# A change to a kernel

A Trainium2 kernel in raw Bass. Each change is traced through the code before it is run; then its result is given, and at the end why.

## The inputs

From the reference program:

~~~python
kernel_name = 'mk_macaron_d2_jaxref_r8_36fe85'
~~~

The reference program's inputs, by name, type and shape:

~~~text
L0_attn_x: float32 [8, 256, 128]
L0_attn_Wq: float32 [128, 128]
L0_attn_bq: float32 [128]
L0_attn_Wk: float32 [128, 128]
L0_attn_bk: float32 [128]
L0_attn_Wv: float32 [128, 128]
L0_attn_bv: float32 [128]
L0_attn_Wo: float32 [128, 128]
L0_attn_bo: float32 [128]
L0_attn_Wd: float32 [64, 64]
L0_attn_bd: float32 [64]
L0_attn_Wg: float32 [64, 128]
L0_attn_bg: float32 [64]
L0_attn_Wgp: float32 [128, 64]
L0_attn_bgp: float32 [128]
L0_ffn_gate_w: float32 [128, 8]
L0_ffn_dense_1_w: float32 [8, 512, 128]
L0_ffn_dense_1_b: float32 [8, 512]
L0_ffn_dense_2_w: float32 [8, 128, 256]
L0_ffn_dense_2_b: float32 [8, 128]
L1_attn_source_embedding: float32 [256, 128]
L1_attn_value_embedding: float32 [256, 128]
L1_attn_Wq: float32 [128, 1024]
L1_attn_bq: float32 [1024]
L1_attn_Wk: float32 [128, 1024]
L1_attn_bk: float32 [1024]
L1_attn_Wv: float32 [128, 1024]
L1_attn_bv: float32 [1024]
L1_attn_Wo: float32 [1024, 128]
L1_attn_bo: float32 [128]
L1_attn_ln_g: float32 [128]
L1_attn_ln_b: float32 [128]
L1_ffn_W1: float32 [8, 256, 128]
L1_ffn_b1: float32 [8, 256]
L1_ffn_W2: float32 [8, 128, 256]
L1_ffn_b2: float32 [8, 128]
L1_ffn_Wg: float32 [8, 128]
L1_ffn_bg: float32 [8]
~~~

## The kernel

This version passes the check below. Parts that the changes do not touch are left out, as marked.

~~~python
from contextlib import ExitStack
import numpy as np
import concourse.bass as bass
from concourse import mybir
P = 128
F32 = mybir.dt.float32
BF16 = mybir.dt.bfloat16
U32 = mybir.dt.uint32
ALU = mybir.AluOpType
ACT = mybir.ActivationFunctionType
B, S, D = 8, 256, 128
T = B * S
NT = T // P
CT = 4
CN = CT * P
NC = NT // CT
E = 8
# ... lines 18 to 43 left out
class Chain:
    def __init__(self, eng, sem, base, met):
        self.eng, self.sem, self.base, self.n, self.met = eng, sem, base, 0, met
    def __call__(self, ins):
        self.n += 1
        ins.then_inc(self.sem, 1)
        alone(self.eng, self.sem, self.base + self.n, self.met)
# ... lines 51 to 60 left out
def build(nc, packed, packed_b, x_in, out):
    ctx = ExitStack()
    with ctx:
# ... lines 64 to 91 left out
        small = {n: sb(n, c) for n, c in dict(lg=CT * E, mx=CT * 8, dif=CT, th=CT, idf=2 * CT, pw=2 * CT,
# ... lines 93 to 108 left out
        class Moe:
            def __init__(self, kind, x_ready, sems, before, taken_over=lambda which, e: None):
                self.x_ready = x_ready
                self.taken_over = taken_over
                self.base = before * NC
# ... lines 114 to 117 left out
            PREP_LINKS = 12
            def dve_norm(self, e, c):
                g = self.base + c
# ... lines 121 to 125 left out
                i.then_inc(self.ev["st"], 1)
                alone(e, self.ev["st"], g + 1, s_const)
                for t in range(CT):
                    i = e.bn_aggr(mv[:, 2 * t:2 * t + 2], stats[:, 6 * t:6 * t + 6])
                i.then_inc(self.ev["mv"], 1)
            def pool_rstd(self, e, c):
                g = self.base + c
                alone(e, self.ev["mv"], g + 1, s_const)
                e.tensor_scalar(rstd[:, CT:2 * CT], mv[:, 1:2 * CT:2], LN_EPS, None, ALU.add).then_inc(self.ev["ve"], 1)
                wait(e, self.ev["ve"], g + 1)
                e.tensor_tensor(rstd[:, 0:CT], rstd[:, CT:2 * CT], mhalf[:, 0:CT], ALU.pow).then_inc(self.ev["rstd"], 1)
            def dve_xn(self, e, c):
                g = self.base + c
                wait(e, self.ev["rstd"], g + 1)
                wait(e, self.ev["T"], g)
                for t in range(CT):
                    i = e.tensor_scalar(xn[:, t * P:t * P + P], x[:, bass.ds(c * CN + t * P, P)],
                                        mv[:, 2 * t:2 * t + 1], rstd[:, t:t + 1], ALU.subtract, ALU.mult)
                i.then_inc(self.ev["xn"], 1)
            def pe_T(self, e, c):
                g = self.base + c
                wait(e, self.ev["xn"], g + 1)
                if isinstance(c, int) and c == 0:
                    self.taken_over("pe", e)
                for t in range(CT):
                    i = e.transpose(bank[0][:, t * P:t * P + P], xn[:, t * P:t * P + P], cst("ident"))
                i.then_inc(self.ev["T"], 1)
            def act_xnT(self, e, c):
                g = self.base + c
                wait(e, self.ev["T"], g + 1)
                e.activation(xnT[:, bass.ds(c * CN, CN)], bank[0][:, :], ACT.Copy).then_inc(self.ev["xnT"], 1)
            def pe_LT(self, e, c):
                g = self.base + c
                wait(e, self.ev["xnT"], g + 1)
                e.matmul(bank[0][0:E, :], cst(self.k + "_gw"), xnT[:, bass.ds(c * CN, CN)],
                         start=True, stop=True).then_inc(self.ev["LT"], 1)
            def act_lgT(self, e, c):
                g = self.base + c
                wait(e, self.ev["LT"], g + 1)
                bias = cst(self.k + "_gb", rows=slice(0, E))
                e.activation(lgT[:, :], bank[0][0:E, :], ACT.Identity, bias=bias).then_inc(self.ev["lgT"], 1)
            def pe_LG(self, e, c):
                g = self.base + c
                alone(e, self.ev["lgT"], g + 1, s_const)
                for t in range(CT):
                    i = e.transpose(bank[0][:, t * E:t * E + E], lgT[:, t * P:t * P + P],
                                    cst("ident", 0, E, slice(0, E)))
                i.then_inc(self.ev["LG"], 1)
            def dve_top2(self, e, c):
                g = self.base + c
                m = small
                ch = self.ch = Chain(e, self.ev["dv"], g * self.PREP_LINKS, s_const)
                wait(e, self.ev["LG"], g + 1)
                ch(e.tensor_copy(m["lg"][:, :], bank[0][:, 0:CT * E]))
                for t in range(CT):
                    i = e.max(m["mx"][:, 8 * t:8 * t + 8], m["lg"][:, E * t:E * t + E])
                ch(i)
                mx = m["mx"][:, :].rearrange("p (t k) -> p t k", k=8)
                e.tensor_tensor(m["dif"][:, :], mx[:, :, 0], mx[:, :, 1], ALU.subtract).then_inc(self.ev["dif"], 1)
                for t in range(CT):
                    i = e.max_index(midx[:, 8 * t:8 * t + 8], m["mx"][:, 8 * t:8 * t + 8], m["lg"][:, E * t:E * t + E])
                ch(i)
            def act_th(self, e, c):
                g = self.base + c
                wait(e, self.ev["dif"], g + 1)
                e.activation(small["th"][:, :], small["dif"][:, :], ACT.Tanh, scale=0.5).then_inc(self.ev["th"], 1)
            def dve_comb(self, e, c):
                g = self.base + c
                m, ch = small, self.ch
                ids = midx[:, :].rearrange("p (t k) -> p t k", k=8)
                for k in range(2):
                    i = e.tensor_copy(m["idf"][:, k * CT:k * CT + CT], ids[:, :, k])
                ch(i)
                wait(e, self.ev["th"], g + 1)
                e.tensor_scalar(m["pw"][:, 0:CT], m["th"][:, :], 0.5, 0.5, ALU.mult, ALU.add)
                e.tensor_scalar(m["pw"][:, CT:2 * CT], m["th"][:, :], -0.5, 0.5, ALU.mult, ALU.add)
                def bc(a):
                    return a.unsqueeze(2).to_broadcast([P, 2 * CT, E])
                def wide(a):
                    return a.rearrange("p (k e) -> p k e", e=E)
# ... lines 206 to 211 stand in the diff
                wait(e, self.ev["CT"], g)
                ch(e.tensor_copy(part[:, :, 0, :], f))
                ch(e.tensor_tensor(r, f, part[:, :, 0, :], ALU.subtract))
                ch(e.tensor_copy(part[:, :, 1, :], r))
                ch(e.tensor_tensor(r, r, part[:, :, 1, :], ALU.subtract))
                ch(e.tensor_copy(part[:, :, 2, :], r))
                e.sem_inc(self.ev["c3"], 1)
                assert ch.n == self.PREP_LINKS, ch.n
            def pe_CT(self, e, c):
                g = self.base + c
                wait(e, self.ev["c3"], g + 1)
                to = bank[0][:, :].bitcast(BF16)
                for t in range(CT):
                    i = e.transpose(to[0:PARTS * E, t * P:t * P + P], comb3[:, t * PARTS * E:(t + 1) * PARTS * E],
                                    cst("identb"))
                i.then_inc(self.ev["CT"], 1)
            def act_cT(self, e, c):
                g = self.base + c
                wait(e, self.ev["CT"], g + 1)
# ... lines 231 to 237 stand in the diff
            def hooks(self, which, e, u, c, nxt):
                if self.beside:
                    self.beside(which, e, u)
                if nxt is not None and u in self.HOOKS[which]:
                    self.HOOKS[which][u](self, e, nxt)
            def first(self, which, e, pos):
                if pos in self.HOOKS[which]:
                    self.HOOKS[which][pos](self, e, 0)
            def before(self, c, u, k):
                return (self.base + c) * 2 * E + (u - k if u < AHEAD else max(u - k, 0))
            def pe_first(self, e, c, u):
                g = self.base + c
                if u == 0:
                    wait(e, self.ev["xnT"], g + 1)
                wait(e, self.ev["s2"] if self.glu else self.ev["sg"], self.before(c, u, 1))
                xc = xnT[:, bass.ds(c * CN, CN)]
                if self.glu:
                    if u % 4 == 0:
                        e.wait_ge(s_w[u // 4], 16)
                    for s in range(2):
                        w = (u % 4 * 2 + s) * P
                        i = e.matmul(bank[4 + 2 * s + u % 2][:, :], cst(f"m0_w1{u // 4}", w, w + P), xc, start=True, stop=True)
                else:
                    i = e.matmul(bank[4 + u % 2][:, :], cst("m1_w1", u * P, u * P + P), xc, start=True, stop=True)
                i.then_inc(self.ev["h"], 1)
            def pe_comb(self, e, c, x_):
                if x_ == 0:
                    alone(e, self.ev["cT"], self.base + c + 1, s_const)
                alone(e, self.ev["s2"], self.before(c, 2 * x_, 2), s_const)
                e.matmul(bank[2 + x_ % 2][:, :], cst("sel", x_ * P, x_ * P + P, slice(0, PARTS * E)),
                         combT[:, bass.ds(c * CN, CN)], start=True, stop=True).then_inc(self.ev["cb"], 1)
            def pe_second(self, e, c, u):
                g = self.base + c
                if u == 0:
                    alone(e, self.ev["ye"], g, s_const)
                    for k in range(PARTS):
                        e.matmul(bank[1][:, :], b2p[self.k][:, k * D:k * D + D], combT[:, bass.ds(c * CN, CN)],
                                 start=k == 0, stop=False)
                wait(e, self.hbuf, g * 2 * E + u + 1)
                w2 = cst(f"m0_w2{u // 4}", u % 4 * D, u % 4 * D + D) if self.glu else cst("m1_w2", u * D, u * D + D)
                e.matmul(bank[1][:, :], w2, hb[:, (u % 4) * CN:(u % 4 + 1) * CN],
                         start=False, stop=u == 2 * E - 1).then_inc(self.ev["y"], 1)
            def act_unit(self, e, c, u):
                wait(e, self.ev["h"], (self.base + c) * 2 * E + u + 1)
                wait(e, self.ev["s2"], self.before(c, u, 1))
                o = sg[:, (u % 2) * CN:(u % 2 + 1) * CN]
                if self.glu:
                    i = e.activation(o, bank[4 + u % 2][:, :], ACT.Silu, bias=b1s[:, u:u + 1], scale=ALPHA)
                else:
                    i = e.activation(o, bank[4 + u % 2][:, :], ACT.Relu, bias=cst("m1_b1", u, u + 1))
                i.then_inc(self.ev["sg"], 1)
            def dve_h(self, e, c, u, ahead=True):
                wait(e, self.ev["s2"], (self.base + c) * 2 * E + u + 1)
                wait(e, self.ev["y"], self.before(c, u, 3) if ahead else (self.base + c) * 2 * E)
                e.scalar_tensor_tensor(out=hb[:, (u % 4) * CN:(u % 4 + 1) * CN], in0=vb[:, (u % 2) * CN:(u % 2 + 1) * CN],
                                       scalar=1.0 - LIMIT, in1=s2b[:, (u % 2) * CN:(u % 2 + 1) * CN],
                                       op0=ALU.max, op1=ALU.mult).then_inc(self.hbuf, 1)
            def dve_unit(self, e, c, u, last):
                U, q = (self.base + c) * 2 * E, slice((u % 2) * CN, (u % 2 + 1) * CN)
                cb = bank[2 + u // 2 % 2][:, :]
                if self.glu:
                    wait(e, self.hbuf, self.before(c, u, 1))
                    wait(e, self.ev["h"], U + u + 1)
                    e.tensor_scalar(vb[:, q], bank[6 + u % 2][:, :], b1v[:, u:u + 1], LIMIT + 1.0, ALU.add, ALU.min)
                wait(e, self.ev["sg"], U + u + 1)
                if u % 2 == 0:
                    wait(e, self.ev["cb"], (self.base + c) * E + u // 2 + 1)
                if self.glu:
                    e.scalar_tensor_tensor(out=s2b[:, q], in0=sg[:, q], scalar=SILU_MAX, in1=cb,
                                           op0=ALU.min, op1=ALU.mult).then_inc(self.ev["s2"], 1)
                    if last is not None:
                        self.dve_h(e, *last)
                else:
                    wait(e, self.ev["y"], self.before(c, u, 3))
                    e.tensor_tensor(hb[:, (u % 4) * CN:(u % 4 + 1) * CN], sg[:, q], cb, ALU.mult).then_inc(self.ev["s2"], 1)
            def rotated(self, c, nxt):
                own = [(c, u) for u in range(AHEAD, 2 * E)]
                return own + ([(nxt, u) for u in range(AHEAD)] if nxt is not None else [None] * AHEAD)
            def start(self, which, e):
                if which == "pe":
# ... lines 318 to 329 left out
            def pe_chunk(self, e, c, nxt):
                g = self.base + c
                second = [(c, u) for u in range(1, 2 * E)] + [(nxt, 0)]
                for n, at in enumerate(self.rotated(c, nxt)):
                    if at is not None:
                        self.pe_both(e, *at)
                    if self.beside:
                        self.beside("pe", e, n - 0.5)
# ... lines 338 to 346 left out
            def act_chunk(self, e, c, nxt):
                g = self.base + c
                for n, at in enumerate(self.rotated(c, nxt)):
# ... lines 350 to 353 left out
                    if self.beside:
                        self.beside("act", e, n - 0.5)
# ... lines 356 to 358 left out
            def dve_chunk(self, e, c, nxt):
                g = self.base + c
                last = (c, AHEAD - 1, False)
                for n, at in enumerate(self.rotated(c, nxt)):
# ... lines 363 to 366 left out
                    if self.beside:
                        self.beside("dve", e, n + 0.5)
# ... lines 369 to 374 left out
            def pool_chunk(self, e, c, nxt):
                for u in range(2 * E):
                    self.hooks("pool", e, u, c, nxt)
                    if self.beside:
                        self.beside("pool", e, u + 0.5)
            def run(self, which, e, start, ahead, bank0_free):
                self.beside, self.bank0_free = None, bank0_free
                start(which, e)
                self.start(which, e)
                chunk = dict(pe=self.pe_chunk, act=self.act_chunk, dve=self.dve_chunk, pool=self.pool_chunk)[which]
                if self is m1a:
                    self.beside = a1.keys
                    chunk(e, 0, 1)
                    self.beside = None
                with e.Fori(1 if self is m1a else 0, NC - 1) as c:
                    chunk(e, c, c + 1)
                self.beside = ahead
                chunk(e, NC - 1, None)
        class Sparse:
# ... lines 394 to 402 left out
            def dve_norm(self, e, b, p):
# ... lines 404 to 411 left out
            def pool_rstd(self, e, b, p):
# ... lines 413 to 416 left out
            def dve_xn(self, e, b, p):
# ... lines 418 to 423 left out
            def pe_T(self, e, b, p):
# ... lines 425 to 429 left out
            def act_xT(self, e, b, p):
# ... lines 431 to 616 left out
            TASKS = dict(
                dve=((0, dve_norm, 1), (1, dve_xn, 1), (6, dve_Ve, 1), (6, dve_mix, -1), (7, dve_x, -1)),
                pool=((0, pool_rstd, 1),),
                pe=((1, pe_T, 1), (2, pe_q, 1), (3, pe_k, 1), (4, pe_V, 1), (6, pe_gp, 1),
                    (3, pe_aT, -1), (4, pe_ds, -1)),
                act=((1, act_xT, 1), (2, act_qe, 1), (3, act_ke, 1), (4, act_th, 1), (3, act_aT, -1)))
# ... lines 623 to 710 left out
        class Cross:
            G = FB // 2
            base = 0
# ... lines 714 to 718 left out
            def dve_norm(self, e, c):
# ... lines 720 to 727 left out
            def pool_rstd(self, e, c):
# ... lines 729 to 732 left out
            def dve_xn(self, e, c):
# ... lines 734 to 740 left out
            def pe_T(self, e, c):
# ... lines 742 to 746 left out
            def act_xT(self, e, c):
# ... lines 748 to 803 left out
            def dve_split(self, e, u):
                ch = Chain(e, self.ev["sp"], u.n * 5, s_const)
# ... lines 806 to 810 left out
                for k in range(PARTS):
                    ch(e.tensor_copy(part[:, :, k, :], r))
                    if k < PARTS - 1:
                        ch(e.tensor_tensor(r, r, part[:, :, k, :], ALU.subtract))
# ... lines 815 to 852 left out
            def act_e(self, e, c, h):
                for t in range(2):
                    wait(e, self.ev["S"], 2 * (c * H1 + h) + t + 1)
                    wait(e, self.ev["PV"], c * H1 + h - 1)
                    e.activation(AT[:, ((h % 2) * 2 + t) * CN:((h % 2) * 2 + t + 1) * CN], bank[2 + t][:, :], ACT.Exp,
                                 scale=DH1 ** -0.5).then_inc(self.ev["e"], 1)
            def pe_PV(self, e, c, h):
                wait(e, self.ev["de"], c * H1 + h - 1)
                if h == 0:
                    wait(e, self.ev["Ve"], 4)
                wait(e, self.ev["e"], 2 * (c * H1 + h) + 2)
                for t in range(2):
                    v = (t * FB + h // 2) * 3 * DH1 + (h % 2) * DH1
                    i = e.matmul(bank[4 + h % 2][:, :], VO[:, v:v + P], AT[:, ((h % 2) * 2 + t) * CN:((h % 2) * 2 + t + 1) * CN],
                                 start=t == 0, stop=t == 1)
                i.then_inc(self.ev["PV"], 1)
            def act_cp(self, e, c, h):
                f = h // 2
                own, other = (slice(0, 64), slice(64, P)) if h % 2 == 0 else (slice(64, P), slice(0, 64))
                q = slice((f % 2) * CN, (f % 2 + 1) * CN)
                wait(e, self.ev["PV"], c * H1 + h + 1)
                wait(e, self.ev["O"], FB * c + f - 1)
                e.activation(denb[own, q], bank[4 + h % 2][other, :], ACT.Copy)
                e.activation(ctxb[own, q], bank[4 + h % 2][own, :], ACT.Copy).then_inc(self.ev["de"], 1)
            def dve_rec(self, e, c, f):
                q = slice((f % 2) * CN, (f % 2 + 1) * CN)
                wait(e, self.ev["de"], c * H1 + 2 * f + 2)
                e.reciprocal(denb[:, q], denb[:, q]).then_inc(self.ev["den"], 1)
            def dve_nrm(self, e, c, f):
                q = slice((f % 2) * CN, (f % 2 + 1) * CN)
                wait(e, self.ev["den"], FB * c + f + 1)
                e.tensor_tensor(ctxb[:, q], ctxb[:, q], denb[:, q], ALU.mult).then_inc(self.ev["nrm"], 1)
            def pe_O(self, e, c, f):
                if f == 0:
                    wait(e, self.ev["z"], c)
                    e.matmul(bank[1][:, :], cst("ones", rows=slice(0, 1)), cst("a1_bo", rows=slice(0, 1)), start=True, stop=False)
                wait(e, self.ev["nrm"], FB * c + f + 1)
                for q in range(CT):
                    i = e.matmul(bank[1][:, q * P:q * P + P], ctxb[:, (f % 2) * CN + q * P:(f % 2) * CN + q * P + P],
                                 cst("a1_wo", f * P, f * P + P), start=False, stop=f == FB - 1 and q == CT - 1)
                i.then_inc(self.ev["O"], 1)
            def dve_tail(self, e, c):
                wait(e, self.ev["O"], FB * c + FB)
                wait(e, self.ev["keep"], c + 1)
                wait(e, self.ev["x"], c)
                e.tensor_tensor(z[:, :], bank[1][:, :], tkeep[:, :], ALU.add).then_inc(self.ev["z"], 1)
                alone(e, self.ev["z"], c + 1, s_const)
                for t in range(CT):
                    i = e.bn_stats(stats2[:, 6 * t:6 * t + 6], z[:, t * P:t * P + P])
                i.then_inc(self.ev["st2"], 1)
                alone(e, self.ev["st2"], c + 1, s_const)
                for t in range(CT):
                    i = e.bn_aggr(mv2[:, 2 * t:2 * t + 2], stats2[:, 6 * t:6 * t + 6])
                i.then_inc(self.ev["mv2"], 1)
            def pool_end(self, e, c):
                zz = z[:, :].rearrange("p (q d) -> p q d", q=CT)
                def row(name):
                    return cst(name).unsqueeze(1).to_broadcast([P, CT, D])
                ch = Chain(e, self.ev["z2"], c * 4, s_const)
                alone(e, self.ev["rstd2"], c + 1, s_const)
                for t in range(CT):
                    i = e.tensor_scalar(z[:, t * P:t * P + P], z[:, t * P:t * P + P], mv2[:, 2 * t:2 * t + 1], rstd2[:, t:t + 1],
                                        ALU.subtract, ALU.mult)
                ch(i)
                ch(e.tensor_tensor(zz, zz, row("a1_g"), ALU.mult))
                ch(e.tensor_tensor(zz, zz, row("a1_b"), ALU.add))
                xc = x[:, bass.ds(c * CN, CN)]
                ch(e.tensor_tensor(xc, xc, z[:, :], ALU.add))
                e.sem_inc(self.ev["x"], 1)
            def pool_keep(self, e, c):
                alone(e, self.ev["xn"], c + 1, s_const)
                alone(e, self.ev["z"], c, s_const)
                e.tensor_copy(tkeep[:, :], xn[:, :]).then_inc(self.ev["keep"], 1)
            def pool_tail(self, e, c):
                alone(e, self.ev["mv2"], c + 1, s_const)
                e.tensor_scalar(rstd2[:, CT:2 * CT], mv2[:, 1:2 * CT:2], LN_EPS2, None, ALU.add).then_inc(self.ev["ve2"], 1)
                wait(e, self.ev["ve2"], c + 1)
                e.tensor_tensor(rstd2[:, 0:CT], rstd2[:, CT:2 * CT], mhalf[:, 0:CT], ALU.pow).then_inc(self.ev["rstd2"], 1)
            UNIT = dict(
                pe=each_block(pe_q, 0) + [(2, pe_ss, 0), (2, pe_ss, 1), (3, pe_ss, 2), (4, pe_ss, 3), (6, pe_rT)] + each_block(pe_rb, 7, 0),
# ... lines 933 to 939 stand in the diff
            def norm(self, which, e, c, k):
                for at, task in self.NORM[which]:
                    if at == k:
                        task(self, e, c)
            def step(self, which, e, c, h, nxt, last=None):
                half, k = h // 8, h % 8
                u = Unit(nxt if half else c, 1 - half) if half == 0 or nxt is not None else None
                def beside(of=slice(None)):
                    if u is not None:
                        self.unit(which, e, u, k, of)
                if which == "pe":
                    if k < 7:
                        self.pe_S(e, c, h + 1)
                        if k < 4:
                            beside(slice(0, 1))
                        self.pe_PV(e, c, h)
                        if h == 1 and last is not None:
                            self.pe_O(e, last, FB - 1)
                        beside(slice(1 if k < 4 else 0, None))
                    else:
                        self.pe_PV(e, c, h)
                        beside(slice(0, 2))
                        if half == 0:
                            self.pe_S(e, c, h + 1)
                        elif nxt is not None:
                            self.pe_S(e, nxt, 0)
                        beside(slice(2, None))
                    if h % 2 == 0 and h > 2:
                        self.pe_O(e, c, h // 2 - 2)
                    elif h == 0 and last is not None:
# ... lines 970 to 983 stand in the diff
                    beside(slice(0, n))
                    if h % 2 == 0 and pair[0] is not None:
                        self.dve_rec(e, *pair)
                    beside(slice(n, None))
                    if h % 2 == 0 and pair[0] is not None:
                        self.dve_nrm(e, *pair)
                    if h == 2 and last is not None:
                        self.dve_tail(e, last)
                else:
                    beside()
                if half == 0 and nxt is not None:
                    self.norm(which, e, nxt, k)
                if half == 1 and nxt is None:
                    self.ahead(which, e, 2 * k)
                    self.ahead(which, e, 2 * k + 1)
            def chunk(self, which, e, c, nxt):
                if which == "pool":
                    self.pool_keep(e, c)
                for h in range(3, H1):
                    self.step(which, e, c, h, nxt)
                if nxt is not None:
                    for h in range(3):
                        self.step(which, e, nxt, h, None, last=c)
                elif which == "pe":
                    self.pe_O(e, c, FB - 2)
                    self.pe_O(e, c, FB - 1)
                elif which == "act":
                    self.act_cp(e, c, H1 - 1)
                elif which == "dve":
                    self.dve_rec(e, c, FB - 1)
                    self.dve_nrm(e, c, FB - 1)
                    self.dve_tail(e, c)
                if which == "pool":
                    self.pool_tail(e, c)
                    self.pool_end(e, c)
            def keys(self, which, e, pos):
                for n in (0, 1) if pos == 0 else (2, 3) if pos == 1 else ():
                    if which == "pe":
                        self.pe_V(e, n)
                    elif which == "dve":
                        self.dve_V(e, n)
                if pos == 1 and which in ("pe", "act"):
                    wait(e, self.ev["Ve"], 4)
                n = int(2 * (pos - 1.5))
                if 0 <= n < 28 and n % 14 % 2 == 0 or n in (13, 27):
                    self.unit(which, e, Unit(None, n // 14), 7 if n % 14 == 13 else n % 14 // 2)
            def first(self, which, e, pos):
                if pos == 0 and which == "dve":
                    wait(e, ms["T"], m1a.base + NC)
                for k in range(8):
                    if pos == k - 3:
                        self.norm(which, e, 0, k)
                    if pos == 3 + 1.5 * k:
                        self.unit(which, e, Unit(0, 0), k)
            def run(self, which, e, start, ahead, bank0_free):
                start(which, e)
                self.ahead = ahead
                if which == "pe":
                    self.pe_S(e, 0, 0)
                for h in range(3):
                    self.step(which, e, 0, h, None)
                with e.Fori(0, NC - 1) as c:
                    self.chunk(which, e, c, c + 1)
                self.chunk(which, e, NC - 1, None)
        kn = sb("kn", FB * S)
        qn = sb("qn", FB * CN)
        exb = sb("exb", 2 * CN)
        rrb, sqb = vb, s2b
        ssb = sb("ssb", CT * FB)
        rib = sb("rib", CT * FB)
        rp3 = sb("rp3", CT * PARTS * FB, BF16)
        rp = sb("rp", CN, BF16, PARTS * FB)
        VO = sb("VO", 2 * FB * 3 * DH1)
        AT = hb
        sS = sb("sS", 4 * 2 * S)
        ctxb, denb = sS[:, 0:2 * CN], sS[:, 2 * CN:4 * CN]
        tkeep = sb("tkeep", CN)
        z = yT
        stats2 = sb("stats2", CT * 6)
        mv2 = sb("mv2", CT * 2)
        rstd2 = sb("rstd2", 2 * CT)
        axT = sb("axT", S)
        xsum = sb("xsum", 1)
        qT = [sb(f"qT{n}", 2 * S) for n in range(2)]
        kT = [sb(f"kT{n}", 2 * S) for n in range(2)]
        V0 = [sb(f"V0{n}", 2 * H0 * (DH0 + 1)) for n in range(2)]
        gsm = sb("gsm", 2, F32, 64)
        bgh = sb("bgh", 1, F32, 64)
        gate = [sb(f"gate{n}", 2) for n in range(2)]
        wk, msk = sg[:, 0:2 * S], vb[:, 0:2 * S]
        m8s = sb("m8s", 4 * 8 * ROUNDS)
        negm = sb("negm", 4)
        eS, pS, pT = hb[:, 0:4 * S], hb[:, 4 * S:8 * S], qn[:, 0:4 * S]
        rden = sb("rden", H0)
        attn, aT, mixt, mix = (s2b[:, n * S:n * S + S] for n in range(4))
        SILU_MAX = float(ALPHA * LIMIT / (1.0 + np.exp(-ALPHA * LIMIT)))
        b1s = sb("b1s", 2 * E)
        b1v = sb("b1v", 2 * E)
        b2p = {k: sb("b2p_" + k, PARTS * D, BF16, PARTS * E) for k in ("m0", "m1")}
        b2r = sb("b2r", D)
        def setup_dve(e):
            ch = Chain(e, s_setup, 0, s_const)
            e.memset(mhalf[:, :], -0.5).then_inc(s_const, 1)
            e.wait_ge(s_ld[0], 16)
            b1 = cst("m0_b1").rearrange("p (u s) -> p u s", s=2)
            e.tensor_scalar(b1s[:, :], b1[:, :, 0], ALPHA, None, ALU.mult)
            ch(e.tensor_scalar(b1v[:, :], b1[:, :, 1], 1.0, None, ALU.add))
            exact_b2(ch, e, "m0", ALPHA)
            e.sem_inc(s_const, 1)
        def exact_b2(ch, e, k, f):
            r = slice(0, PARTS * E)
            p = b2p[k]
            ch(e.tensor_scalar(b2r[r, :], cst(k + "_b2", rows=r), f, None, ALU.mult))
            for n in range(PARTS):
                ch(e.tensor_copy(p[:, n * D:n * D + D], b2r[r, :]))
                if n < PARTS - 1:
                    ch(e.tensor_tensor(b2r[r, :], b2r[r, :], p[:, n * D:n * D + D], ALU.subtract))
        def setup_late(e):
            ch = Chain(e, s_setup, 7, s_const)
            for n in (2, 3, 4):
                e.wait_ge(s_ld[n], 16)
            exact_b2(ch, e, "m1", 1.0)
            for v in V0:
                e.memset(v[:, DH0::DH0 + 1], 1.0)
            e.memset(VO[:, :].rearrange("p (f s d) -> p f s d", s=3, d=DH1)[:, :, 1, :], 1.0)
            ch(e.tensor_scalar(bgh[:, :], cst("a0_bg", rows=slice(0, 64)), 0.5, None, ALU.mult))
            e.sem_inc(s_const, 1)
        def after(stage):
            return lambda e, c: wait(e, stage.ev["x"], stage.base + c + 1)
        ms = events("moe", ("st", "mv", "ve", "rstd", "xn", "T", "xnT", "LT", "lgT", "LG", "dif", "th", "c3",
                                           "CT", "cT", "h", "cb", "sg", "s2", "hb", "y", "ye", "yt", "x", "dv"))
        def a0_done(which, e):
            wait(e, a0.ev["gate"] if which == "pe" else a0.ev["T"], B)
        def a1_done(which, e):
            if which == "pe":
# ... lines 1119 to 1122 left out
        def a0_x_ready(e, b, p):
            if isinstance(b, int) and b == 0:
                wait(e, m0a.ev["x"], m0a.base + 1)
                wait(e, ms["T"], m0a.base + NC)
            else:
                wait(e, m0a.ev["x"], m0a.base + NC)
# ... lines 1129 to 1136 left out
        def run_all(which, e):
            for n, stage in enumerate(stages):
                def start(which, e, n=n):
# ... lines 1140 to 1146 left out
                    elif stage is m1a:
                        wait(e, ms["hb"], stage.base * 2 * E)
                    elif which != "pool":
                        wait(e, stages[n - 1].ev["x"], stages[n - 1].base + NC)
# ... lines 1151 to 1164 left out
        def _(e):
# ... lines 1166 to 1177 left out
            wait(e, last.ev["x"], B if last is a0 else last.base + NC)
# ... lines 1179 to 1277 left out
~~~

## The check

Each version is built for the chip and then run in the instruction-level simulator with its race detector on. The run must end, and the outputs must be finite and agree with the reference within bounds. A version can fail by a data race, a semaphore race, a deadlock, NaN or inf, wrong values, a read of memory that it has not written, or a refusal by the build. The simulator fills memory that was never written with NaN and refuses most reads of bytes that still belong to an earlier tile.

## Change 1, to the kernel above

~~~diff
--- before.py
+++ after.py
@@ -206,6 +206,9 @@
                 ch(e.tensor_tensor(wide(m["eq"][:, :]), wide(cst("iota")), bc(m["idf"][:, :]), ALU.is_equal))
                 ch(e.tensor_tensor(wide(m["eq"][:, :]), wide(m["eq"][:, :]), bc(m["pw"][:, :]), ALU.mult))
                 ch(e.tensor_tensor(m["comb"][:, :], m["eq"][:, 0:CT * E], m["eq"][:, CT * E:], ALU.add))
+            def dve_parts(self, e, c):
+                g = self.base + c
+                m, ch = small, self.ch
                 part = comb3[:, :].rearrange("p (t k e) -> p t k e", k=PARTS, e=E)
                 f = m["comb"][:, :].rearrange("p (t e) -> p t e", e=E)
                 r = m["rest"][:, :].rearrange("p (t e) -> p t e", e=E)
@@ -231,7 +234,7 @@
                 e.activation(combT[:, bass.ds(c * CN, CN)], bank[0][:, :].bitcast(BF16)[0:PARTS * E, 0:CN],
                              ACT.Copy).then_inc(self.ev["cT"], 1)
             HOOKS = dict(
-                dve={0: dve_norm, 1: dve_xn, 6: dve_top2, 8: dve_comb},
+                dve={0: dve_norm, 1: dve_xn, 6: dve_top2, 8: dve_comb, 9: dve_parts},
                 pool={0: pool_rstd},
                 pe={2: pe_T, 4: pe_LT, 5: pe_LG, 11: pe_CT},
                 act={2: act_xnT, 4: act_lgT, 7: act_th, 11: act_cT})
@@ -933,7 +936,7 @@
                 act=[(7, act_rT), (5, act_sse)] + each_block(act_ex, 1) + each_block(act_relu, 0) + each_block(act_sq, 1),
                 dve=[(6, dve_split)] + each_block(dve_elu, 1) + each_block(dve_min, 0) + each_block(dve_qn, 7, 0),
                 pool=[(5, pool_ri)])
-            NORM = dict(pe=[(5, pe_T)], act=[(5, act_xT)], dve=[(3, dve_norm), (4, dve_xn)], pool=[(3, pool_rstd)])
+            NORM = dict(pe=[(5, pe_T)], act=[(6, act_xT)], dve=[(3, dve_norm), (4, dve_xn)], pool=[(3, pool_rstd)])
             def unit(self, which, e, u, k, of=slice(None)):
                 for at, task, *f in [t for t in self.UNIT[which] if t[0] == k][of]:
                     task(self, e, u, *f)
@@ -970,14 +973,11 @@
                         self.pe_O(e, last, FB - 2)
                 elif which == "act":
                     self.act_e(e, c, h)
-                    if k == 5:
-                        beside()
                     if h > 0:
                         self.act_cp(e, c, h - 1)
                     elif last is not None:
                         self.act_cp(e, last, H1 - 1)
-                    if k != 5:
-                        beside()
+                    beside()
                 elif which == "dve":
                     n = 1 if 0 < k < 7 else 0
                     pair = (c, h // 2 - 1) if h > 0 else (last, FB - 1)
~~~

### Trace

1. The hunks in order.
   - Hunk 1 cuts `dve_comb` after `m["comb"]`. A new `dve_parts` takes the bf16 split into `comb3`, the wait on `CT`, the increment of `c3` and the assert.
   - Hunk 2 adds `9: dve_parts` to the DVE hooks.
   - Hunk 3 moves `act_xT` of the Cross norm from k=5 to k=6; `pe_T` stays at 5.
   - Hunk 4 makes ACT always run `act_cp` before `beside()`, where at k=5 `beside()` used to come first.

2. Hunk 1, names and counts. `dve_parts` sets `g`, `m`, `ch`, `part`, `f` and `r` itself, and `ch` is the object stored by `dve_top2`. Links: `dve_top2` gives 3 (copy, max, max_index); `dve_comb` gives 1 for `idf` and 3 for eq, mult and comb, making 7; `dve_parts` gives 5. The total is 12, equal to `PREP_LINKS`. The last `ch` of `dve_comb` waits for `m["comb"]` to complete, so the later read at hook 9 is ordered.

3. Hunk 2, can the later `c3` block anyone? `pe_CT` at PE hook 11 does `wait(e, self.ev["c3"], g + 1)`. DVE reaches hook 9 without needing PE position 11, and `wait(e, self.ev["CT"], g)` needs only the previous chunk's `pe_CT`. In the Cross tail, `self.ahead(which, e, 2 * k)` and `2 * k + 1` cover 0 to 15, so 9 is called. The calls made by the left-out Sparse and start lines are not printed. No fault follows here.

4. Hunk 4 at h=5. ACT runs `act_e(5)`, then `act_cp(4)`, which waits for `PV` of head 4 (PE step 4) and for `O` at `FB*c + 1`. PE issued `pe_O(c, 0)` at h=4. Both come from PE work before step 5, so `act_sse` is merely later. At h=13, `act_cp(12)` has f=6 and needs `O` at `FB*c + 5`; `pe_O(c, 4)` is issued at h=12. The order is legal.

5. Hunk 3 in the steady loop. With half 0, PE runs `pe_T` at k=5 and ACT runs `act_xT` after step 6. ACT step 6 needs `S` for head 6, issued by PE at step 5, and `PV` for head 5, also step 5. The first user of the next chunk's rows is `Unit(nxt, 0)` at h=8, one full step after k=6. A cycle does not form here, whichever of PE's later tasks reuses the transpose bank.

6. Hunk 3 at the other caller of the norm, `first`, which prepares chunk 0 beside the preceding stage:
   `for k in range(8): if pos == k - 3: self.norm(which, e, 0, k)` then `if pos == 3 + 1.5 * k: self.unit(which, e, Unit(0, 0), k)`.
   - Before: DVE norm at pos 0 and xn at pos 1; `pe_T` at pos 2; `act_xT` at pos 2. The unit starts at pos 3.
   - After: `act_xT` has k=6, so pos 3, the very position at which unit step 0 starts.

7. Which goes first on ACT at pos 3? The loop takes k=0 first: `3 == 0 - 3` is false, but `3 == 3 + 1.5 * 0` is true, so `unit(..., Unit(0, 0), 0)` is emitted. The trips k=1 to 5 emit nothing at pos 3. At k=6, `3 == 6 - 3` is true and `act_xT` is emitted. ACT's queue therefore holds unit step 0 ahead of `act_xT`. The Trainium skill gives ScalarE a strict FIFO queue, so the later copy cannot overtake.

8. What is in unit step 0? `UNIT` has `each_block(act_relu, 0)` for ACT and `each_block(pe_q, 0)` for PE, beside `each_block(dve_min, 0)` and `each_block(act_ex, 1)`. Step 0 thus pairs `pe_q` of block 0 with `act_relu` of block 0, which consumes that projection. The bodies of `act_xT`, `pe_q` and `act_relu` and the helper `each_block` are left out. Their names and places give the dataflow: `pe_T` transposes xn into PSUM, `act_xT` evacuates it, and `pe_q` projects it.

9. Following it for chunk 0: ACT stops in `act_relu(0)` for the result of `pe_q(0)`. PE stops in `pe_q(0)` for the first `act_xT`. That `act_xT` stands behind `act_relu(0)` on ACT. Could another copy meet PE's wait? Chunk 0 is normed only through `first`, and its semaphore has no earlier increment by this task, so nothing else releases PE. This is a closed two-engine cycle on every schedule.

10. Does pos 3 really reach ACT? `hooks` calls `self.beside(which, e, u)` with whole u, and `run` sets `self.beside = ahead` for the last MoE chunk, so u=3 is the natural call; the line inside `act_chunk` that calls `hooks` is not printed.

11. Weighing: the split of `dve_comb` and the `act_cp` order hold. The moved `act_xT` lands behind its own consumer in the lead-in of Cross. If the hidden `pe_q` lacked its wait, a race would replace the hang. The forecast is a deadlock as the last chunk of the stage before Cross runs.

Verdict before the run: it deadlocks (chance of passing: 9 in 100).

### Result

The version deadlocked.

~~~text
DeadlockException: Deadlock detected!
simulate(): machine quiescent with 5 timeline(s) still parked — deadlock:
  Core 0: ACT waits for PE, PE waits for ACT.
  The program has branches, so an instruction said to be still to come may never run.
  Core 0: ACT is stuck at I-2057 (EventSemaphore, just before kernel.py:768): a1_q (Sem184) is 9 and must be >= 10. PE I-9200 (Matmult, kernel.py:763) would add 1, but comes 1 instruction after I-9199, where PE is stuck; 15 more instructions would add to it.
  Core 0: PE is stuck at I-9199 (EventSemaphore, just before kernel.py:763): a1_xT (Sem183) is 1 and must be >= 2. ACT I-2060 (Activation, kernel.py:752) would add 1, but comes 2 instructions after I-2057, where ACT is stuck; 1 more instruction would add to it.
  Core 0: PL is stuck at I-824 (EventSemaphore, just before kernel.py:806): a1_sse (Sem191) is 3 and must be >= 4. ACT I-2113 (Activation, kernel.py:801) would add 1, but comes 36 instructions after I-2057, where ACT is stuck; 3 more instructions would add to it.
  Core 0: SP is stuck at I-65 (DMACopy, kernel.py:1179): moe_x (Sem139) is 12 and must be >= 17. DVE I-6619 (TensorScalarPtr, kernel.py:375) would add 1, but comes 42 instructions after I-6544, where DVE is stuck; 2 more instructions would add to it.
  Core 0: DVE is stuck at I-6544 (EventSemaphore, just before kernel.py:774): a1_rr (Sem185) is 9 and must be >= 10. ACT I-2058 (Activation, kernel.py:768) would add 1, but comes 1 instruction after I-2057, where ACT is stuck; 15 more instructions would add to it.
~~~

## Trying a fix

Steps 6 to 9 found this: ACT, at I-2057 before `act_relu`, needs `a1_q` >= 10 and reads 9; PE, at I-9199 before `pe_q`, needs `a1_xT` >= 2 and reads 1; I-2060 comes later on ACT. `first` must emit the norm task before the unit at position 3.

~~~diff
--- before.py
+++ after.py
@@ -1034,4 +1034,5 @@
                     if pos == k - 3:
                         self.norm(which, e, 0, k)
+                for k in range(8):
                     if pos == 3 + 1.5 * k:
                         self.unit(which, e, Unit(0, 0), k)
~~~

With two loops in `first`, ACT meets `act_xT` before `act_relu` at position 3. The message shows ACT reaching that place while PE stands in `pe_q`, and `pe_T` lies earlier on PE, so both can proceed. No count or buffer changes, and no other position carries both kinds of task. The remaining risk is a hidden bank reuse, by `pe_rT` or another left-out task, in the steady loop where `act_xT` stays at k=6. A pass is the likelier outcome. Chance of passing: 82 in 100.

The patched version passed the check.

The run confirms that emitting the norm tasks of a position before its unit task ends the deadlock; the patched version was not run on a chip. The patch cures the fault and gives up no hunk: `act_xT` stays at k=6 and `act_cp` stays first. The run found no fault from the bank reuse that the forecast feared among left-out tasks. It tested all hunks together, so none is proven alone.

## Why change 1 failed

The deciding rule is that a wait holds every later instruction on its engine. The message shows it, and the Trainium skill's page "TensorE: Matmul & The Clock Gate" gives ScalarE a strict FIFO queue. Before the change `act_xT` had k=5 and was emitted at pos 2, ahead of the unit; that protected the same loop. A chip would hang too (not run).

The trace in hindsight. Steps 6 to 9 decided it, and they hold. Step 8 inferred the dataflow from names, since `act_xT`, `pe_q` and `act_relu` are left out; the waits on a1_q and a1_xT bear it out, and with it the closed cycle of step 9. The printed lines do not show where the 1 that a1_xT reads comes from. The message names two instructions still to add to it, I-2060 and one more, and the printed code emits the norm in two places, `first` and the steady loop, so the `act_xT` of chunk 0 had not run. Step 10 left open whether pos 3 reaches ACT; the stuck ACT instruction settles that. Step 11's doubt, a race if `pe_q` lacked its wait, is settled too: PE is parked on a1_xT. Step 3 left the calls in unprinted lines open, and step 4 judged the `act_cp` order legal; the patched version keeps all four hunks unaltered and passes.

To carry over. When a task's index moves in a table that several callers read, recompute for each caller the position and the emission order. On the task's own engine, no wait that can be met only after the task, directly or through other engines, may stand ahead of it. Look with care where one loop interleaves two position formulas.
